# A change to a kernel

A Trainium2 kernel in raw Bass. Each change is traced through the code before it is run; then its result is given, and at the end why.

## The inputs

From the reference program:

~~~python
kernel_name = 'mk_adaln_attn_ffn_d1_seqx_r8_e28fe4'
~~~

The reference program's inputs, by name, type and shape:

~~~text
x: float32 [8, 128, 512]
itok_B_3_7: int32 [8]
itok_B_0_23: int32 [8]
L0_cond_weight: float32 [8, 512, 512]
L0_attn_wq: float32 [512, 512]
L0_attn_wk: float32 [128, 512]
L0_attn_wv: float32 [128, 512]
L0_attn_wo: float32 [512, 512]
L0_cond2_W: float32 [512, 512]
L0_cond2_b: float32 [512]
L0_cond2_lora_As: float32 [32, 512, 16]
L0_cond2_lora_Bs: float32 [32, 16, 512]
L0_ffn_gate_q: int32 [1376, 512]
L0_ffn_gate_scale: float32 [1376]
L0_ffn_gate_A: float32 [512, 32]
L0_ffn_gate_B: float32 [32, 1376]
L0_ffn_up_q: int32 [1376, 512]
L0_ffn_up_scale: float32 [1376]
L0_ffn_up_A: float32 [512, 32]
L0_ffn_up_B: float32 [32, 1376]
L0_ffn_down_q: int32 [512, 1376]
L0_ffn_down_scale: float32 [512]
L0_ffn_down_A: float32 [1376, 32]
L0_ffn_down_B: float32 [32, 512]
~~~

## The kernel

This version passes the check below. Parts that the changes do not touch are left out, as marked.

~~~python
from contextlib import ExitStack
import concourse.bass as bass
from concourse import mybir
ALU = mybir.AluOpType
ACT = mybir.ActivationFunctionType
AX_X = mybir.AxisListType.X
F32 = mybir.dt.float32
F32R = mybir.dt.float32r
BF16 = mybir.dt.bfloat16
I32 = mybir.dt.int32
P = 128
H = 512
KB = H // P
B, S = 8, 128
HALVES = 2
NB = B // HALVES
T = NB * S
NH, NKV, HD = 32, 8, 16
GROUPS = NH // NKV
PAIRS = NKV // 2
QK_SCALE = HD ** -0.5
ADAPTERS, SLOTS, R2 = 8, 32, 16
R = 32
I_TILES = 11
IP = I_TILES * P
PROJ = 6
Q_ZERO, Q_STEP, LR_SCALE, LORA_SCALE = 7.5, 0.005, 0.02, 2.0
D_CHUNKS = (I_TILES + 1) // 2
W_CHUNKS = I_TILES + D_CHUNKS
U_CHUNKS = W_CHUNKS - I_TILES % 2
PROJ_BANK = (4, 5, 6, 7, 0, 2)
ROT = 1 + GROUPS
S_BANK = (4, 5, 3)
ST_BANK = (6, 7)
LATE = D_CHUNKS - 3
ORDER = [x for s in range(8 * NB) for x in [("scores", s)] + ([("max", s // 8 - 1)] if s > 8 and s % 8 == 1 else [])]
ORDER.append(("max", NB - 1))
LEAD = 14
ON = NB - 1 + GROUPS
ST_ORDER = [0, 2, 4, 6, 1, 3, 5, 7]
MASKED = -1e30
REC = 0
EVACUATE_AT = 4
NORMALISE_AT = 1
SPLIT_AT = 2
SHIFT_AT = 6
RECIPROCALS_AT = (25, 26, 27, 28, 32, 33, 34, 35)
VALUES_AT = (0, 2)
WARM = (8, 12, 12, 3, 2, 10)
def adaln_attn_ffn(nc, xT, ids, cond_w, proj_w, wo_w, c2_w, c2_b, c2_A, c2_B, gu_q, dn_q, scales,
                   gA, uA, gB, uB, dA, dB, rope_tab, causal, eye, key_rows, head_cols, out):
    with ExitStack() as ctx:
        def sb(name, shape, dt):
            return ctx.enter_context(nc.sbuf_tensor(name, shape, dt))
        def sem(name):
            return ctx.enter_context(nc.semaphore(name))
        bank = [ctx.enter_context(nc.psum_tensor(f"bank{k}", [P, T], F32)) for k in range(8)]
        projw = sb("projw", [P, 2, KB, PROJ * P], F32R)
        wow = sb("wow", [P, 2, KB, H], F32R)
        guA = sb("guA", [P, 2, KB, 4, R], F32R)
        guB = sb("guB", [P, 2, IP], F32R)
        dnA = sb("dnA", [P, I_TILES, 4, R], F32R)
        dnB = sb("dnB", [P, H], F32R)
        headsel = sb("headsel", [NH, NKV, P], F32R)
        rope = sb("rope", [P, 2, S], F32)
# ... lines 66 to 76 left out
        with nc.sbuf_tensor("qlm0", [P, GROUPS, T], F32R) as qlm0:
# ... lines 78 to 90 left out
        with nc.sbuf_tensor("rawp", [P, KB, PROJ * P], F32) as raw_proj:
# ... lines 92 to 105 left out
        raw_w2 = stage_flat[:, 0:2048].rearrange("p (k n) -> p k n", k=KB)
        raw_wo = stage_flat[:, 2048:4096].rearrange("p (k n) -> p k n", k=KB)
        raw_B = stage_flat[:, 2048:2048 + IP]
        raw_dB = stage_flat[:, 2048 + IP:2048 + IP + H]
        raw_dA = stage_flat[:, 2048 + IP:2048 + IP + I_TILES * R].rearrange("p (n r) -> p n r", r=R)
        raw_guA = stage_flat[:, 2048:3072].rearrange("p (w k c r) -> p w k c r", w=2, k=KB, c=4)
        U_SLOT = (2, 3, 6, 7)
        R_SLOT = (2, 4, 5, 6, 7)
        kdup = (slots[:, 3, :], nrm[:, 1, :])
        qlm = (qlm0[:, :, :], wf[:, :, :].rearrange("p a n -> p (a n)").rearrange("p (j n) -> p j n", j=GROUPS))
        def hid(n, part):
            if n < 4:
                return xcf[:, 1024 * n + 512 * part:1024 * n + 512 * part + 512]
            at = (1024 * (n - 4) if n < 8 else 8192 + 1024 * (n - 8)) + 512 * part
            return arena[:, at:at + 512]
        def f(ap):
            return ap.bitcast(F32)
        def wi(m):
            return (m + 2) % 4
        wi_uses = [len([m for m in range(W_CHUNKS) if wi(m) == s]) for s in range(4)]
        def wait_convert(eng, i, m):
            s = wi(m)
            eng.wait_ge(s_wi[s], 16 * (i * wi_uses[s] + m // 4 + 1))
            if 2 <= m < I_TILES + 2:
                eng.wait_ge(s_gu, i * I_TILES + m - 1)
            elif m >= I_TILES + 2:
                eng.wait_ge(s_dn, i * D_CHUNKS + m - I_TILES - 1)
        s_wi = [sem(f"s_wi{n}") for n in range(4)]
# ... lines 134 to 136 left out
        s_x = [sem(f"s_xin{n}") for n in range(NB)]
        s_ids = sem("s_ids")
        s_rawp = [sem(f"s_rawp{n}") for n in range(KB)]
        s_condb = sem("s_condb")
        s_w2raw = sem("s_w2raw")
        s_raw = [sem(f"s_raw{n}") for n in range(4)]
        s_c2 = sem("s_c2")
        s_zeros = sem("s_zeros")
        s_la = sem("s_la")
        s_lb = sem("s_lb")
        s_reshi = sem("s_reshi")
        s_reslo = sem("s_reslo")
        s_w2lo = sem("s_w2lo")
        s_w2hi = sem("s_w2hi")
        s_wf = sem("s_wf")
        s_wfu = sem("s_wfu")
        s_hlo = sem("s_hlo")
        s_t = sem("s_t")
        s_y = sem("s_y")
        s_out = [sem(f"s_out{n}") for n in range(HALVES)]
        s_const = sem("s_const")
        s_projhi = sem("s_projhi")
        s_cond = sem("s_cond")
        s_xchi = sem("s_xchi")
        s_rope = sem("s_rope")
# ... lines 162 to 189 left out
        s_alo = sem("s_alo")
        s_p = sem("s_p")
        s_x1lo = sem("s_x1lo")
        s_init = sem("s_init")
# ... lines 194 to 219 left out
        def _(sp):
            def load_adapter(i, b):
                a = sp.value_load(ids_sb[0:1, i * NB + b:i * NB + b + 1], min_val=0, max_val=ADAPTERS - 1)
                sp.dma_start(adapter[b], cond_w[bass.ds(a, 1)].rearrange("a p n -> p (a n)")).then_inc(s_wc[b], 16)
            def load_x(i):
                for b in range(NB):
                    sp.dma_start(xres[:, :, S * b:S * b + S], xT[i, :, :, S * b:S * b + S]).then_inc(s_x[b], 16)
# ... lines 227 to 229 left out
            for i in range(HALVES):
# ... lines 231 to 246 left out
                for b in range(NB):
                    a = sp.value_load(ids_sb[0:1, B + i * NB + b:B + i * NB + b + 1], min_val=0, max_val=SLOTS - 1)
                    sp.dma_start(loraA[:, b, :, :].rearrange("p k r -> p (k r)"),
                                 c2_A[bass.ds(a, 1)].rearrange("a p n -> p (a n)")).then_inc(s_la, 16)
                    sp.dma_start(loraB[32 * b:32 * b + R2, :],
                                 c2_B[bass.ds(a, 1)].rearrange("a r n -> r (a n)")).then_inc(s_lb, 16)
                def load_w2():
                    sp.wait_ge(s_ST, (i + 1) * 8 * NB)
                    sp.dma_start(stage_flat[:, 0:2048], c2_w).then_inc(s_w2raw, 16)
                if i:
                    load_w2()
                else:
                    for r, parts in enumerate([[(0, gB), (IP, dB)], [(0, uB), (IP, dA)], [(0, gA), (512, uA)]]):
                        sp.wait_ge(s_reshi, (1, 3, 7)[r])
                        sp.wait_ge(s_reslo, (1, 3, 5)[r])
                        for at, src in parts:
                            sp.dma_start(stage_flat[:, 2048 + at:2048 + at + src.shape[1]],
                                         src).then_inc(s_raw[r + 1], 16)
                    load_w2()
                    sp.wait_ge(s_reshi, 8)
                    sp.wait_ge(s_reslo, 6)
                for m in range(W_CHUNKS):
                    s = wi(m)
                    if m < 2:
                        sp.wait_ge(s_condb, i * (NB - 1) + 2)
                    elif m < 4:
                        sp.wait_ge(s_w2lo, i * KB + KB)
                        sp.wait_ge(s_w2hi, i * KB + KB)
                    else:
                        sp.wait_ge(s_wf, i * W_CHUNKS + m - 3)
                        sp.wait_ge(s_wfu, i * U_CHUNKS + m - 3)
                    n = 512 if m == W_CHUNKS - 1 and I_TILES % 2 else 1024
                    src = gu_q[m] if m < I_TILES else dn_q[m - I_TILES, :, 0:n]
                    sp.dma_start(stage[:, s, 0:n].bitcast(I32), src).then_inc(s_wi[s], 16)
                if i + 1 < HALVES:
# ... lines 282 to 298 left out
        def _(act):
# ... lines 300 to 303 left out
            def project_hi(k):
                act.wait_ge(s_rawp[k], 16)
                nc.scalar.activation(projw[:, 0, k, :], raw_proj[:, k, :], ACT.Copy).then_inc(s_projhi, 1)
            def resident_hi(r):
                act.wait_ge(s_raw[r], 16 if r == 0 else 32)
                if r == 0:
                    nc.scalar.activation(wow[:, 0, :, :], raw_wo, ACT.Copy).then_inc(s_reshi, 1)
                elif r == 1:
                    nc.scalar.activation(guB[:, 0, :], raw_B, ACT.Copy).then_inc(s_reshi, 1)
                    nc.scalar.activation(dnB[:, :], raw_dB, ACT.Copy).then_inc(s_reshi, 1)
                elif r == 2:
                    nc.scalar.activation(guB[:, 1, :], raw_B, ACT.Copy).then_inc(s_reshi, 1)
                    for c in (0, 1, 3):
                        nc.scalar.activation(dnA[:, :, c, :], raw_dA, ACT.Copy).then_inc(s_reshi, 1)
                else:
                    nc.scalar.activation(guA[:, :, :, :, :], raw_guA, ACT.Copy).then_inc(s_reshi, 1)
            for i in range(HALVES):
                if i == 0:
                    project_hi(0)
                for k in range(KB):
                    act.wait_ge(s_cond, i * KB + k + 1)
                    nc.scalar.activation(xc[:, 0, k, :], bank[k][:, :], ACT.Copy).then_inc(s_xchi, 1)
                if i == 0:
                    for k in range(1, KB):
                        project_hi(k)
                    act.wait_ge(s_const, 16 * 7)
                def k_hi(t):
                    act.wait_ge(s_kdup[t], 32 * (i + 1))
                    nc.scalar.activation(khi[64:128, t, :], kdup[t][64:128, :], ACT.Copy).then_inc(s_khi, 1)
                def k_masked(t):
                    act.wait_ge(s_klo, i * 2 + t + 1)
                    for g in range(4):
                        nc.scalar.activation(khl[:, 4 * t + g, :], kdup[t], ACT.Copy,
                                             scale=keyrow[:, g:g + 1]).then_inc(s_km, 1)
                def q_hi(j):
                    act.wait_ge(s_rope, i * GROUPS + j + 1)
                    if i == 0 and j == 0:
                        act.wait_ge(s_projlo, KB)
                    for t in range(2):
                        for r in (t, 1 - t):
                            nc.scalar.activation(qhh[64 * r:64 * r + 64, t, j, :], slots[64 * t:64 * t + 64, 4 + j, :],
                                                 ACT.Copy).then_inc(s_qhi, 1)
# ... lines 346 to 354 left out
                def copy_shift(b):
                    act.wait_ge(s_shift, i * NB + b + 1)
                    nc.scalar.activation(qlm[1][64:64 + NH, :, S * b:S * b + S],
                                         f(qlm[0][64:64 + NH, :, S * b:S * b + S]), ACT.Copy).then_inc(s_shift2, 1)
                def evacuate(b):
                    act.wait_ge(s_pused, i * 8 + 2 * b + 2)
                    if b:
                        act.wait_ge(s_on, i * (NB - 1) + b)
                    nc.scalar.activation(pv[:, :], bank[0][:, :], ACT.Copy).then_inc(s_pv, 1)
                def attention_hi(b):
                    act.wait_ge(s_on, i * (NB - 1) + b + 1)
                    nc.scalar.activation(att[:, 0, :, S * b:S * b + S],
                                         nrm[:, b % 2, :].rearrange("p (j n) -> p j n", j=GROUPS),
                                         ACT.Copy).then_inc(s_ahi, 1)
                copy_shift(0)
                for b in range(NB):
                    for n in range(NKV):
                        if b and n == EVACUATE_AT:
                            evacuate(b - 1)
                        if b > 1 and n == SPLIT_AT:
                            attention_hi(b - 2)
                        act.wait_ge(s_ST, i * 32 + 8 * b + n + 1)
                        if b:
                            act.wait_ge(s_pused, i * 8 + 2 * b - (1 if n < 4 else 0))
                        nc.scalar.activation(slots[:, n, :], bank[ST_BANK[n % 2]][:, :], ACT.Exp,
                                             scale=QK_SCALE).then_inc(s_exp, 1)
                        if n == SHIFT_AT and b + 1 < NB:
                            copy_shift(b + 1)
                    if i == 0 and b < 3:
                        resident_hi(b)
                attention_hi(NB - 2)
                b = NB - 1
                for j in range(GROUPS):
                    act.wait_ge(s_onlast, i * GROUPS + j + 1)
                    nc.scalar.activation(att[:, 0, j, S * b:S * b + S], nrm[:, b % 2, S * j:S * j + S],
                                         ACT.Copy).then_inc(s_ahi, 1)
                act.wait_ge(s_w2raw, i * 16 + 16)
                for k in range(KB):
                    nc.scalar.activation(w2[:, 0, k, :], raw_w2[:, k, :], ACT.Copy).then_inc(s_w2hi, 1)
                for k in range(KB):
                    act.wait_ge(s_x1, i * KB + k + 1)
                    nc.scalar.activation(x1[:, 0, k, :], xres[:, k, :], ACT.Copy).then_inc(s_x1hi, 1)
                if i == 0:
                    resident_hi(3)
                def convert(m):
                    if m == W_CHUNKS - 1 and I_TILES % 2:
                        return
                    wait_convert(act, i, m)
                    nc.scalar.activation(wf[:, m % 2, 512:1024], stage[:, wi(m), 512:1024].bitcast(I32), ACT.Copy,
                                         bias=-Q_ZERO).then_inc(s_wfu, 1)
                for k in range(KB):
                    act.wait_ge(s_c2, i * KB + k + 1)
                    nc.scalar.activation(xb[:, 0, k, :], bank[k][:, :], ACT.Identity,
                                         bias=bias2[:, k:k + 1]).then_inc(s_xbhi, 1)
                convert(0)
                convert(1)
                def tanh(n):
                    act.wait_ge(s_g, i * I_TILES + n + 1)
                    nc.scalar.activation(slots[:, 4 + n % 2, :], slots[:, n % 2, :], ACT.Tanh,
                                         scale=0.5).then_inc(s_th, 1)
                def hidden_hi(n):
                    act.wait_ge(s_h, i * I_TILES + n + 1)
                    nc.scalar.activation(hid(n, 0), slots[:, U_SLOT[n % 4], :], ACT.Copy).then_inc(s_hhi, 1)
# ... lines 418 to 436 left out
                for m in range(I_TILES + 2, W_CHUNKS):
                    convert(m)
        @block.gpsimd
        def _(pool):
            nc.gpsimd.memset(vpad[:, :, :, :], 0.0).then_inc(s_zeros, 1)
            nc.gpsimd.memset(ones2[:, :, :], 0.0).then_inc(s_zeros, 1)
            nc.gpsimd.memset(lorah[:, :], 0.0).then_inc(s_zeros, 1)
            nc.gpsimd.memset(loraB[:, :], 0.0).then_inc(s_zeros, 1)
            pool.wait_ge(s_zeros, 4)
            nc.gpsimd.memset(ones2[:, 0, 0:16], 1.0).then_inc(s_zeros, 1)
            nc.gpsimd.memset(ones2[:, 1, 16:32], 1.0).then_inc(s_zeros, 1)
            pool.wait_ge(s_const, 16 * 7)
            def resident_lo(r):
                sub = nc.gpsimd.tensor_tensor
                pool.wait_ge(s_reshi, (1, 3, 7, 8)[r])
                if r == 0:
                    sub(wow[:, 1, :, :], raw_wo, f(wow[:, 0, :, :]), ALU.subtract).then_inc(s_reslo, 1)
                elif r == 1:
                    pool.wait_ge(s_p, 16)
                    sub(guB[96:128, 0, :], raw_B[96:128], f(guB[96:128, 0, :]), ALU.subtract).then_inc(s_reslo, 1)
                    sub(dnB[96:128, :], raw_dB[96:128], f(dnB[96:128, :]), ALU.subtract).then_inc(s_reslo, 1)
                    pool.wait_ge(s_reslo, 3)
                elif r == 2:
                    pool.wait_ge(s_p, 24)
                    sub(guB[96:128, 1, :], raw_B[96:128], f(guB[96:128, 1, :]), ALU.subtract).then_inc(s_reslo, 1)
                    pool.wait_ge(s_reslo, 4)
                    sub(dnA[:, :, 2, :], raw_dA, f(dnA[:, :, 0, :]), ALU.subtract).then_inc(s_reslo, 1)
                else:
                    sub(guA[:, :, :, 2, :], raw_guA[:, :, :, 2, :], f(guA[:, :, :, 0, :]), ALU.subtract).then_inc(s_reslo, 1)
            for i in range(HALVES):
                def rotate(t):
                    x, sw = slots[:, R_SLOT[t], :], slots[:, t % 2, :]
                    pool.wait_ge(s_sw, i * ROT + t + 1)
                    sw3 = sw.rearrange("p (b n) -> p b n", b=NB)
                    sin = rope[:, 1:2, :].broadcast_to([P, NB, S])
                    nc.gpsimd.tensor_tensor(sw3, sw3, sin, ALU.mult).then_inc(s_sin, 1)
                    pool.wait_ge(s_sin, i * GROUPS + t)
                    pool.wait_ge(s_cos, i * ROT + t + 1)
                    nc.gpsimd.tensor_tensor(x, x, sw, ALU.add).then_inc(s_rope, 1)
                pool.wait_ge(s_init, 3)
                if i:
                    pool.wait_ge(s_dno, i * KB)
                for b in range(NB):
                    pool.dma_start(ksel[64:64 + NH, :, S * b:S * b + S], headsel[:, :, :]).then_inc(s_sel, 16)
                for t in range(1, ROT):
                    rotate(t)
                for t in range(2):
                    pool.wait_ge(s_km, i * 8 + 4 * t + 4)
                    pool.dma_start(ksel[0:64, 4 * t:4 * t + 4, :], khl[0:64, 4 * t:4 * t + 4, :]).then_inc(s_ksel[t], 16)
                def normalise(b):
                    pool.wait_ge(s_pv, i * (NB - 1) + b + 1)
                    pool.wait_ge(s_rec, i * 16 + 4 * b + 4)
                    nc.gpsimd.tensor_tensor(nrm[:, b % 2, :], pv[:, :], nrm[:, b % 2, :], ALU.mult).then_inc(s_on, 1)
                def attention_lo(b):
                    pool.wait_ge(s_ahi, i * ON + b + 1)
                    nc.gpsimd.tensor_tensor(att[:, 1, :, S * b:S * b + S],
                                            nrm[:, b % 2, :].rearrange("p (j n) -> p j n", j=GROUPS),
                                            f(att[:, 0, :, S * b:S * b + S]), ALU.subtract).then_inc(s_alo, 1)
                for b in range(NB):
                    for n in range(NKV):
                        if b > 1 and n == NORMALISE_AT:
                            normalise(b - 2)
                        if b > 1 and n == SPLIT_AT + 1:
                            attention_lo(b - 2)
                        pool.wait_ge(s_exp, i * 32 + 8 * b + n + 1)
                        p = slots[:, n, :].rearrange("p (j q) -> p j q", j=GROUPS)
                        nc.gpsimd.affine_select(out=p, in_=p, compare_op=ALU.is_ge, fill=0.0, base=0,
                                                pattern=[[0, GROUPS], [1, S]],
                                                channel_multiplier=-1).then_inc(s_p, 1)
                    if i == 0 and b < 3:
                        resident_lo(b)
                normalise(NB - 2)
                attention_lo(NB - 2)
                b = NB - 1
                for j in range(GROUPS):
                    pool.wait_ge(s_ahi, i * ON + b + j + 1)
                    nc.gpsimd.tensor_tensor(att[:, 1, j, S * b:S * b + S], nrm[:, b % 2, S * j:S * j + S],
                                            f(att[:, 0, j, S * b:S * b + S]), ALU.subtract).then_inc(s_alo, 1)
                for k in range(KB):
                    pool.wait_ge(s_w2hi, i * KB + k + 1)
                    nc.gpsimd.tensor_tensor(w2[:, 1, k, :], raw_w2[:, k, :], f(w2[:, 0, k, :]),
                                            ALU.subtract).then_inc(s_w2lo, 1)
                for k in range(KB):
                    pool.wait_ge(s_x1hi, i * KB + k + 1)
                    nc.gpsimd.tensor_tensor(x1[:, 1, k, :], xres[:, k, :], f(x1[:, 0, k, :]),
                                            ALU.subtract).then_inc(s_x1lo, 1)
                if i == 0:
                    resident_lo(3)
                for n in range(I_TILES):
                    pool.wait_ge(s_hhi, i * I_TILES + n + 1)
                    nc.gpsimd.tensor_tensor(hid(n, 1), slots[:, U_SLOT[n % 4], :], f(hid(n, 0)),
                                            ALU.subtract).then_inc(s_hlo, 1)
        @block.vector
        def _(dve):
            dve.wait_ge(s_const, 16 * 7)
            nc.vector.tensor_scalar(scale[:, :], scale[:, :], Q_STEP, None, ALU.mult).then_inc(s_init, 1)
            nc.vector.tensor_copy(eyeb[:, :], eyef[:, :]).then_inc(s_init, 1)
            nc.vector.tensor_reduce(headrow[:, :], eyef[0:NH, 0:NH].rearrange("h (g j) -> h g j", j=GROUPS),
                                    AX_X, ALU.max).then_inc(s_headrow, 1)
            dve.wait_ge(s_headrow, 1)
            nc.vector.tensor_copy(headsel[:, :, :], headrow[:, :].rearrange("h (g o) -> h g o", o=1)
                                  .broadcast_to([NH, NKV, P])).then_inc(s_init, 1)
            def project_lo(k):
                dve.wait_ge(s_projhi, k + 1)
                nc.vector.tensor_tensor(projw[:, 1, k, :], raw_proj[:, k, :], f(projw[:, 0, k, :]),
                                        ALU.subtract).then_inc(s_projlo, 1)
            for i in range(HALVES):
                if i == 0:
                    project_lo(0)
                for k in range(KB):
                    dve.wait_ge(s_xchi, i * KB + k + 1)
                    nc.vector.tensor_tensor(xc[:, 1, k, :], bank[k][:, :], f(xc[:, 0, k, :]),
                                            ALU.subtract).then_inc(s_xclo, 1)
                if i == 0:
                    for k in range(1, KB):
                        project_lo(k)
                def rotate(t):
                    ps = bank[PROJ_BANK[t]]
                    dve.wait_ge(s_proj, i * PROJ + t + 1)
                    if t == 2:
                        dve.wait_ge(s_krope, i + 1)
                    if t >= 3:
                        dve.wait_ge(s_rope, i * GROUPS + t - 2)
                    nc.vector.stream_shuffle(slots[:, t % 2, :], ps[:, :],
                                             [16 * (p // 16) + (p + 8) % 16 for p in range(32)]).then_inc(s_sw, 1)
                    cos = rope[:, 0:1, :].broadcast_to([P, NB, S])
                    nc.vector.tensor_tensor(slots[:, R_SLOT[t], :].rearrange("p (b n) -> p b n", b=NB),
                                            ps[:, :].rearrange("p (b n) -> p b n", b=NB), cos,
                                            ALU.mult).then_inc(s_cos, 1)
                def rotate_k():
                    x, sw = slots[:, R_SLOT[0], :], slots[:, 0, :]
                    sw3 = sw.rearrange("p (b n) -> p b n", b=NB)
                    dve.wait_ge(s_sw, i * ROT + 1)
                    nc.vector.tensor_tensor(sw3, sw3, rope[:, 1:2, :].broadcast_to([P, NB, S]),
                                            ALU.mult).then_inc(s_ksin, 1)
                    dve.wait_ge(s_ksin, i + 1)
                    dve.wait_ge(s_cos, i * ROT + 1)
                    nc.vector.tensor_tensor(x, x, sw, ALU.add).then_inc(s_krope, 1)
                def k_lo(t):
                    dve.wait_ge(s_khi, i * 2 + t + 1)
                    nc.vector.tensor_tensor(kdup[t][64:128, :], kdup[t][64:128, :], f(khi[64:128, t, :]),
                                            ALU.subtract).then_inc(s_klo, 1)
                def q_lo(j):
                    dve.wait_ge(s_qhi, i * 16 + 4 * j + 3)
                    for t in range(2):
                        nc.vector.tensor_tensor(qlm[t][0:64, j, :], slots[64 * t:64 * t + 64, 4 + j, :],
                                                f(qhh[64 * t:64 * t + 64, t, j, :]), ALU.subtract).then_inc(s_qlo, 1)
                def maxima(s):
                    b, j, t = s // 8, s % 8 // 2, s % 2
                    at = S_BANK[ORDER.index(("scores", s)) % 3]
                    dve.wait_ge(s_S, i * 32 + s + 1)
                    nc.vector.tensor_reduce(mx[:, b % 2, 4 * t:4 * t + 4, j],
                                            bank[at][:, :].rearrange("p (g k) -> p g k", g=4),
                                            AX_X, ALU.max).then_inc(s_max, 1)
                def store_shift(b):
                    dve.wait_ge(s_mT, i * NB + b + 1)
                    at = S_BANK[ORDER.index(("max", b)) % 3]
                    mt = bank[at][0:NH, 0:S].rearrange("h (o q) -> h o q", o=1).broadcast_to([NH, GROUPS, S])
                    sel = headcol[:, :].rearrange("h (j o) -> h j o", o=1).broadcast_to([NH, GROUPS, S])
                    nc.vector.tensor_tensor(qlm[0][64:64 + NH, :, S * b:S * b + S], mt, sel,
                                            ALU.mult).then_inc(s_shift, 1)
                def reciprocal(b, j):
                    if j == 0:
                        dve.wait_ge(s_pused, i * 8 + 2 * b + 2)
                        if b >= 2:
                            dve.wait_ge(s_alo, i * ON + b - 1)
                    nc.vector.reciprocal(nrm[:, b % 2, S * j:S * j + S], bank[1 + b % 2][:, S * j:S * j + S]).then_inc(s_rec, 1)
                rotate(0)
                rotate_k()
# ... lines 606 to 611 left out
                def read(n):
                    kind, at = ORDER[n]
                    (maxima if kind == "scores" else store_shift)(at)
                q_lo(0)
                read(0)
# ... lines 617 to 629 left out
                for c in range(2):
                    nc.vector.tensor_copy(vp[:, :, :, c, 16 * c:16 * c + 16], vt[:, :, :, c, :]).then_inc(s_v, 1)
                todo = [(b, j) for b in range(NB - 1) for j in range(GROUPS)]
                for n in range(11, len(ORDER)):
                    read(n)
                    if n in RECIPROCALS_AT:
                        reciprocal(*todo.pop(0))
                for b, j in todo:
                    reciprocal(b, j)
                b = NB - 1
                for j in range(GROUPS):
                    reciprocal(b, j)
                    dve.wait_ge(s_rec, i * 16 + 4 * b + j + 1)
                    nc.vector.tensor_tensor(nrm[:, b % 2, S * j:S * j + S], bank[0][:, S * j:S * j + S],
                                            nrm[:, b % 2, S * j:S * j + S], ALU.mult).then_inc(s_onlast, 1)
                for k in range(KB):
                    dve.wait_ge(s_wo, i * KB + k + 1)
                    nc.vector.tensor_tensor(xres[:, k, :], bank[4 + k][:, :], xres[:, k, :],
                                            ALU.add).then_inc(s_x1, 1)
                for b in range(NB):
                    dve.wait_ge(s_lh, i * NB + b + 1)
                    nc.vector.tensor_scalar(lorah[32 * b:32 * b + R2, S * b:S * b + S],
                                            bank[4][32 * b:32 * b + R2, 0:S], LORA_SCALE, None,
                                            ALU.mult).then_inc(s_lhs, 1)
                for k in range(KB):
                    dve.wait_ge(s_xbhi, i * KB + k + 1)
                    nc.vector.scalar_tensor_tensor(out=xb[:, 1, k, :], in0=bank[k][:, :], scalar=bias2[:, k:k + 1],
                                                   in1=f(xb[:, 0, k, :]), op0=ALU.add,
                                                   op1=ALU.subtract).then_inc(s_xblo, 1)
                def low_rank(k, w, ps):
                    dve.wait_ge(s_zp, i * 3 + k + 1)
                    nc.vector.tensor_copy(z[:, w, :], ps[:, :]).then_inc(s_zhi, 1)
                    dve.wait_ge(s_zhi, i * 3 + k + 1)
                    nc.vector.tensor_tensor(z[R:2 * R, w, :], ps[R:2 * R, :], f(z[R:2 * R, w, :]),
                                            ALU.subtract).then_inc(s_z, 1)
                def convert(m):
                    wait_convert(dve, i, m)
                    nc.vector.tensor_scalar(wf[:, m % 2, 0:512], stage[:, wi(m), 0:512].bitcast(I32), -Q_ZERO, None,
                                            ALU.add).then_inc(s_wf, 1)
                def hidden(n):
                    g, u, th = slots[:, n % 2, :], slots[:, U_SLOT[n % 4], :], slots[:, 4 + n % 2, :]
                    dve.wait_ge(s_th, i * I_TILES + n + 1)
                    nc.vector.scalar_tensor_tensor(out=th, in0=th, scalar=1.0, in1=g, op0=ALU.add,
                                                   op1=ALU.mult).then_inc(s_h1, 1)
                    dve.wait_ge(s_h1, i * I_TILES + n + 1)
                    dve.wait_ge(s_u, i * I_TILES + n + 1)
                    nc.vector.scalar_tensor_tensor(out=u, in0=th, scalar=0.5, in1=u, op0=ALU.mult,
                                                   op1=ALU.mult).then_inc(s_h, 1)
                convert(0)
# ... lines 679 to 681 left out
                for n in range(I_TILES):
# ... lines 683 to 685 left out
                    dve.wait_ge(s_tgu, i * 2 * I_TILES + 2 * n + 1)
                    nc.vector.scalar_tensor_tensor(out=g, in0=gl[:, :], scalar=LR_SCALE, in1=g, op0=ALU.mult,
                                                   op1=ALU.add).then_inc(s_g, 1)
                    dve.wait_ge(s_tgu, i * 2 * I_TILES + 2 * n + 2)
                    nc.vector.scalar_tensor_tensor(out=u, in0=ul[:, :], scalar=LR_SCALE, in1=u, op0=ALU.mult,
                                                   op1=ALU.add).then_inc(s_u, 1)
                    if n:
# ... lines 693 to 699 left out
                for k in range(KB):
                    dve.wait_ge(s_dl, i * KB + k + 1)
                    nc.vector.scalar_tensor_tensor(out=slots[:, k, :], in0=bank[k][:, :], scalar=LR_SCALE,
                                                   in1=xres[:, k, :], op0=ALU.mult, op1=ALU.add).then_inc(s_t, 1)
                for k in range(KB):
                    dve.wait_ge(s_t, i * KB + k + 1)
                    dve.wait_ge(s_dno, i * KB + k + 1)
                    nc.vector.scalar_tensor_tensor(out=slots[:, k, :], in0=bank[4 + k][:, :],
                                                   scalar=scale[:, 2 * I_TILES + k:2 * I_TILES + k + 1],
                                                   in1=slots[:, k, :], op0=ALU.mult, op1=ALU.add).then_inc(s_y, 1)
        @block.tensor
        def _(pe):
            mm = nc.tensor.matmul
            def split3(ps, whi, wlo, xhi, xlo, start, stop):
                mm(ps, whi, xhi, start=start, stop=False)
                mm(ps, whi, xlo, start=False, stop=False)
                return mm(ps, wlo, xhi, start=False, stop=stop)
            def keep_warm(n, k):
                for _ in range(n):
                    mm(bank[k][:, :], eyeb[:, :], maskq[:, :], start=True, stop=True)
            pe.wait_ge(s_init, 3)
            keep_warm(WARM[0], 0)
            for i in range(HALVES):
# ... lines 723 to 737 left out
                def project(t, k):
                    last = split3(bank[PROJ_BANK[t]][:, :], projw[:, 0, k, P * t:P * t + P],
                                  projw[:, 1, k, P * t:P * t + P], xc[:, 0, k, :], xc[:, 1, k, :],
                                  k == 0, k == KB - 1)
                    if k == KB - 1:
                        last.then_inc(s_proj, 1)
# ... lines 744 to 751 left out
                def bank_read(n):
                    if n >= 3:
                        kind, at = ORDER[n - 3]
                        if kind == "scores":
                            pe.wait_ge(s_max, i * 32 + at + 1)
                        else:
                            pe.wait_ge(s_shift, i * NB + at + 1)
                    elif n == 0:
                        pe.wait_ge(s_cos, i * ROT + 2)
                def scores(s):
                    b, j, t = s // 8, s % 8 // 2, s % 2
                    n = ORDER.index(("scores", s))
                    ps = bank[S_BANK[n % 3]]
                    if b == 0:
                        pe.wait_ge(s_km, i * 8 + 4 * t + 4)
                        pe.wait_ge(s_qhi, i * 16 + 4 * j + 2 * t + 2)
                    bank_read(n)
                    mm(ps[:, :], eyeb[:, :], maskq[:, :], start=True, stop=False)
                    mm(ps[:, :], qhh[:, t, j, S * b:S * b + S], khl[:, 4 * t:4 * t + 4, S * b:S * b + S],
                       start=False, stop=True).then_inc(s_S, 1)
                def turn_max(b):
                    n = ORDER.index(("max", b))
                    bank_read(n)
                    pe.wait_ge(s_max, i * 32 + 8 * b + 8)
                    nc.tensor.transpose(bank[S_BANK[n % 3]][0:NH, 0:S],
                                        mx[:, b % 2, :, :].rearrange("p g j -> p (g j)"),
                                        eyef[:, :]).then_inc(s_mT, 1)
                def scores_turned(s):
# ... lines 780 to 785 left out
                    if s % 8 == 0:
                        pe.wait_ge(s_shift, i * NB + b + 1)
                    if g // 4 and ST_ORDER.index(4) == s % 8:
                        pe.wait_ge(s_shift2, i * NB + b + 1)
                    if s >= 2:
# ... lines 791 to 795 left out
                def values(b, c):
                    if b == 0:
                        pe.wait_ge(s_v, i * 2 + 2)
                    if c == 0 and b:
                        pe.wait_ge(s_pv, i * (NB - 1) + b)
                    if c == 0 and b > 1:
                        pe.wait_ge(s_rec, i * 16 + 4 * b - 4)
                    pe.wait_ge(s_p, i * 32 + 8 * b + 4 * c + 4)
                    for m in range(PAIRS):
                        mm(bank[0][32 * m:32 * m + 32, :], vpad[:, b, 2 * m + c, :], slots[:, 4 * c + m, :],
                           start=(c == 0), stop=(c == 1), tile_position=(0, 32 * m))
                    for m in range(PAIRS):
                        last = mm(bank[1 + b % 2][32 * m:32 * m + 32, :], ones2[:, c, :], slots[:, 4 * c + m, :],
                                  start=(c == 0), stop=(c == 1), tile_position=(0, 32 * m))
                    last.then_inc(s_pused, 1)
# ... lines 811 to 826 left out
                def issue(n):
                    kind, at = ORDER[n]
                    (scores if kind == "scores" else turn_max)(at)
                for n in range(8, 11):
                    issue(n)
                issued = 11
                for s in range(8 * NB):
                    b, n = s // 8, s % 8
                    scores_turned(s)
                    while issued < min(LEAD + s + 1 + s // 8, len(ORDER)):
                        issue(issued)
                        issued += 1
                    for c in range(2):
                        if b and n == VALUES_AT[c]:
                            values(b - 1, c)
                for c in range(2):
                    values(NB - 1, c)
                keep_warm(WARM[5], 3)
                if i == 0:
                    pe.wait_ge(s_reslo, 1)
                for j in range(GROUPS):
                    pe.wait_ge(s_alo, i * ON + NB + j)
                    for o in range(KB):
                        last = split3(bank[4 + o][:, :], wow[:, 0, j, P * o:P * o + P], wow[:, 1, j, P * o:P * o + P],
                                      att[:, 0, j, :], att[:, 1, j, :], j == 0, j == GROUPS - 1)
                        if j == GROUPS - 1:
                            last.then_inc(s_wo, 1)
                for k in range(KB):
                    pe.wait_ge(s_w2lo, i * KB + k + 1)
                    pe.wait_ge(s_x1lo, i * KB + k + 1)
                    if k == KB - 1:
                        pe.wait_ge(s_la, (i + 1) * 16 * NB)
# ... lines 859 to 861 left out
                                          xres[:, kk, S * b:S * b + S], start=(kk == 0), stop=(kk == KB - 1),
                                          tile_position=(0, 32 * b))
                            last.then_inc(s_lh, 1)
                    for o in range(KB):
                        split3(bank[o][:, :], w2[:, 0, k, P * o:P * o + P], w2[:, 1, k, P * o:P * o + P],
                               x1[:, 0, k, :], x1[:, 1, k, :], k == 0, False)
                pe.wait_ge(s_lb, (i + 1) * 16 * NB)
                pe.wait_ge(s_lhs, i * NB + NB)
                for o in range(KB):
                    mm(bank[o][:, :], loraB[:, P * o:P * o + P], lorah[:, :], start=False,
                       stop=True).then_inc(s_c2, 1)
                if i == 0:
                    pe.wait_ge(s_reslo, 6)
                for k in range(KB):
                    pe.wait_ge(s_xblo, i * KB + k + 1)
                    for w in range(2):
                        wt = guA[:, w, k, :, :].rearrange("p c r -> p (c r)")
                        mm(bank[5 + w][:, :], wt, xb[:, 0, k, :], start=(k == 0), stop=False)
                        last = mm(bank[5 + w][:, :], wt, xb[:, 1, k, :], start=False, stop=(k == KB - 1))
                        if k == KB - 1:
                            last.then_inc(s_zp, 1)
                for n in range(I_TILES):
                    ps = [bank[4 * (n % 2) + c] for c in range(4)]
                    if n >= 2:
                        pe.wait_ge(s_u, i * I_TILES + n - 1)
# ... lines 887 to 895 left out
                    for w in range(2):
                        last = mm(ps[2 + w][:, :], guB[:, w, P * n:P * n + P], z[:, w, :], start=True, stop=True)
                    last.then_inc(s_gu, 1)
                pe.wait_ge(s_u, i * I_TILES + I_TILES - 1)
                for c in range(D_CHUNKS):
                    m = I_TILES + c
                    if c == LATE:
                        pe.wait_ge(s_hlo, (i + 1) * I_TILES)
                        for n in range(I_TILES):
                            wt = dnA[:, n, :, :].rearrange("p c r -> p (c r)")
                            mm(bank[0][:, :], wt, hid(n, 0), start=(n == 0), stop=False)
                            last = mm(bank[0][:, :], wt, hid(n, 1), start=False, stop=(n == I_TILES - 1))
                        last.then_inc(s_zp, 1)
                    if c == LATE + 1:
                        pe.wait_ge(s_z, i * 3 + 3)
                        for o in range(KB):
                            mm(bank[o][:, :], dnB[:, P * o:P * o + P], z[:, 0, :], start=True,
                               stop=True).then_inc(s_dl, 1)
                    pe.wait_ge(s_wf, i * W_CHUNKS + m + 1)
# ... lines 915 to 925 left out
def kernel(**inputs):
# ... lines 927 to 931 left out
    def blocks(w):
        return w.reshape(-1, P, w.shape[1]).transpose(1, 0, 2).reshape(P, -1)
    def pad(w, axis):
        n = IP - w.shape[axis]
        return np.pad(w, [(0, n if d == axis else 0) for d in range(w.ndim)])
    arrays = {}
    arrays["xT"] = a["x"].reshape(HALVES, T, KB, P).transpose(0, 3, 2, 1)
# ... lines 939 to 959 left out
    arrays["gA"] = blocks(np.tile(a["L0_ffn_gate_A"], (1, 4)))
    arrays["uA"] = blocks(np.tile(a["L0_ffn_up_A"], (1, 4)))
    arrays["gB"] = np.tile(pad(a["L0_ffn_gate_B"], 1), (4, 1))
    arrays["uB"] = np.tile(pad(a["L0_ffn_up_B"], 1), (4, 1))
    arrays["dA"] = blocks(pad(a["L0_ffn_down_A"], 0))
    arrays["dB"] = np.tile(a["L0_ffn_down_B"], (4, 1))
# ... lines 966 to 968 left out
    arrays["rope_tab"] = np.tile(np.stack([np.cos(angle), np.sin(angle) * sign], 1), (P // HD, 1, 1)).astype(np.float32)
    q, k = np.arange(S)[:, None], np.arange(S)[None, :]
    arrays["causal"] = np.tile(np.where(k <= q, 0.0, MASKED), (1, NB)).astype(ml_dtypes.bfloat16)
# ... lines 972 to 976 left out
    for name, v in arrays.items():
        v = np.ascontiguousarray(v)
        ins[f"in_{name}_dram"] = v
        aps[name] = nc.dram_tensor(f"in_{name}_dram", v.shape, mybir.dt.from_np(v.dtype), kind="ExternalInput").ap()
    out = nc.dram_tensor("out_0_dram", (HALVES, P, KB, T), F32, kind="ExternalOutput").ap()
# ... lines 982 to 986 left out
~~~

## The check

Each version is built for the chip and then run in the instruction-level simulator with its race detector on. The run must end, and the outputs must be finite and agree with the reference within bounds. A version can fail by a data race, a semaphore race, a deadlock, NaN or inf, wrong values, a read of memory that it has not written, or a refusal by the build. The simulator fills memory that was never written with NaN and refuses most reads of bytes that still belong to an earlier tile.

## Change 1, to the kernel above

~~~diff
--- before.py
+++ after.py
@@ -44,7 +44,7 @@
 NORMALISE_AT = 1
 SPLIT_AT = 2
 SHIFT_AT = 6
-RECIPROCALS_AT = (25, 26, 27, 28, 32, 33, 34, 35)
+RECIPROCALS_AT = (28, 29, 30, 31)
 VALUES_AT = (0, 2)
 WARM = (8, 12, 12, 3, 2, 10)
 def adaln_attn_ffn(nc, xT, ids, cond_w, proj_w, wo_w, c2_w, c2_b, c2_A, c2_B, gu_q, dn_q, scales,
@@ -146,6 +146,7 @@
         s_lb = sem("s_lb")
         s_reshi = sem("s_reshi")
         s_reslo = sem("s_reslo")
+        s_wolo = sem("s_wolo")
         s_w2lo = sem("s_w2lo")
         s_w2hi = sem("s_w2hi")
         s_wf = sem("s_wf")
@@ -258,13 +259,16 @@
                 else:
                     for r, parts in enumerate([[(0, gB), (IP, dB)], [(0, uB), (IP, dA)], [(0, gA), (512, uA)]]):
                         sp.wait_ge(s_reshi, (1, 3, 7)[r])
-                        sp.wait_ge(s_reslo, (1, 3, 5)[r])
+                        if r:
+                            sp.wait_ge(s_reslo, 2 * r)
+                        else:
+                            sp.wait_ge(s_wolo, 1)
                         for at, src in parts:
                             sp.dma_start(stage_flat[:, 2048 + at:2048 + at + src.shape[1]],
                                          src).then_inc(s_raw[r + 1], 16)
                     load_w2()
                     sp.wait_ge(s_reshi, 8)
-                    sp.wait_ge(s_reslo, 6)
+                    sp.wait_ge(s_reslo, 5)
                 for m in range(W_CHUNKS):
                     s = wi(m)
                     if m < 2:
@@ -326,6 +330,7 @@
                 if i == 0:
                     for k in range(1, KB):
                         project_hi(k)
+                    resident_hi(0)
                     act.wait_ge(s_const, 16 * 7)
                 def k_hi(t):
                     act.wait_ge(s_kdup[t], 32 * (i + 1))
@@ -380,14 +385,14 @@
                                              scale=QK_SCALE).then_inc(s_exp, 1)
                         if n == SHIFT_AT and b + 1 < NB:
                             copy_shift(b + 1)
-                    if i == 0 and b < 3:
-                        resident_hi(b)
                 attention_hi(NB - 2)
                 b = NB - 1
                 for j in range(GROUPS):
                     act.wait_ge(s_onlast, i * GROUPS + j + 1)
                     nc.scalar.activation(att[:, 0, j, S * b:S * b + S], nrm[:, b % 2, S * j:S * j + S],
                                          ACT.Copy).then_inc(s_ahi, 1)
+                if i == 0:
+                    resident_hi(1)
                 act.wait_ge(s_w2raw, i * 16 + 16)
                 for k in range(KB):
                     nc.scalar.activation(w2[:, 0, k, :], raw_w2[:, k, :], ACT.Copy).then_inc(s_w2hi, 1)
@@ -395,6 +400,7 @@
                     act.wait_ge(s_x1, i * KB + k + 1)
                     nc.scalar.activation(x1[:, 0, k, :], xres[:, k, :], ACT.Copy).then_inc(s_x1hi, 1)
                 if i == 0:
+                    resident_hi(2)
                     resident_hi(3)
                 def convert(m):
                     if m == W_CHUNKS - 1 and I_TILES % 2:
@@ -446,23 +452,8 @@
             nc.gpsimd.memset(ones2[:, 0, 0:16], 1.0).then_inc(s_zeros, 1)
             nc.gpsimd.memset(ones2[:, 1, 16:32], 1.0).then_inc(s_zeros, 1)
             pool.wait_ge(s_const, 16 * 7)
-            def resident_lo(r):
-                sub = nc.gpsimd.tensor_tensor
-                pool.wait_ge(s_reshi, (1, 3, 7, 8)[r])
-                if r == 0:
-                    sub(wow[:, 1, :, :], raw_wo, f(wow[:, 0, :, :]), ALU.subtract).then_inc(s_reslo, 1)
-                elif r == 1:
-                    pool.wait_ge(s_p, 16)
-                    sub(guB[96:128, 0, :], raw_B[96:128], f(guB[96:128, 0, :]), ALU.subtract).then_inc(s_reslo, 1)
-                    sub(dnB[96:128, :], raw_dB[96:128], f(dnB[96:128, :]), ALU.subtract).then_inc(s_reslo, 1)
-                    pool.wait_ge(s_reslo, 3)
-                elif r == 2:
-                    pool.wait_ge(s_p, 24)
-                    sub(guB[96:128, 1, :], raw_B[96:128], f(guB[96:128, 1, :]), ALU.subtract).then_inc(s_reslo, 1)
-                    pool.wait_ge(s_reslo, 4)
-                    sub(dnA[:, :, 2, :], raw_dA, f(dnA[:, :, 0, :]), ALU.subtract).then_inc(s_reslo, 1)
-                else:
-                    sub(guA[:, :, :, 2, :], raw_guA[:, :, :, 2, :], f(guA[:, :, :, 0, :]), ALU.subtract).then_inc(s_reslo, 1)
+            pool.wait_ge(s_reshi, 1)
+            nc.gpsimd.tensor_tensor(wow[:, 1, :, :], raw_wo, f(wow[:, 0, :, :]), ALU.subtract).then_inc(s_wolo, 1)
             for i in range(HALVES):
                 def rotate(t):
                     x, sw = slots[:, R_SLOT[t], :], slots[:, t % 2, :]
@@ -503,8 +494,6 @@
                         nc.gpsimd.affine_select(out=p, in_=p, compare_op=ALU.is_ge, fill=0.0, base=0,
                                                 pattern=[[0, GROUPS], [1, S]],
                                                 channel_multiplier=-1).then_inc(s_p, 1)
-                    if i == 0 and b < 3:
-                        resident_lo(b)
                 normalise(NB - 2)
                 attention_lo(NB - 2)
                 b = NB - 1
@@ -520,8 +509,6 @@
                     pool.wait_ge(s_x1hi, i * KB + k + 1)
                     nc.gpsimd.tensor_tensor(x1[:, 1, k, :], xres[:, k, :], f(x1[:, 0, k, :]),
                                             ALU.subtract).then_inc(s_x1lo, 1)
-                if i == 0:
-                    resident_lo(3)
                 for n in range(I_TILES):
                     pool.wait_ge(s_hhi, i * I_TILES + n + 1)
                     nc.gpsimd.tensor_tensor(hid(n, 1), slots[:, U_SLOT[n % 4], :], f(hid(n, 0)),
@@ -536,6 +523,18 @@
             dve.wait_ge(s_headrow, 1)
             nc.vector.tensor_copy(headsel[:, :, :], headrow[:, :].rearrange("h (g o) -> h g o", o=1)
                                   .broadcast_to([NH, NKV, P])).then_inc(s_init, 1)
+            def resident_lo(r):
+                sub = nc.vector.tensor_tensor
+                dve.wait_ge(s_reshi, (1, 3, 7, 8)[r])
+                if r == 3:
+                    sub(guA[:, :, :, 2, :], raw_guA[:, :, :, 2, :], f(guA[:, :, :, 0, :]),
+                        ALU.subtract).then_inc(s_reslo, 1)
+                    return
+                sub(guB[96:128, r - 1, :], raw_B[96:128], f(guB[96:128, r - 1, :]), ALU.subtract).then_inc(s_reslo, 1)
+                if r == 1:
+                    sub(dnB[96:128, :], raw_dB[96:128], f(dnB[96:128, :]), ALU.subtract).then_inc(s_reslo, 1)
+                else:
+                    sub(dnA[:, :, 2, :], raw_dA, f(dnA[:, :, 0, :]), ALU.subtract).then_inc(s_reslo, 1)
             def project_lo(k):
                 dve.wait_ge(s_projhi, k + 1)
                 nc.vector.tensor_tensor(projw[:, 1, k, :], raw_proj[:, k, :], f(projw[:, 0, k, :]),
@@ -642,10 +641,15 @@
                     dve.wait_ge(s_rec, i * 16 + 4 * b + j + 1)
                     nc.vector.tensor_tensor(nrm[:, b % 2, S * j:S * j + S], bank[0][:, S * j:S * j + S],
                                             nrm[:, b % 2, S * j:S * j + S], ALU.mult).then_inc(s_onlast, 1)
+                if i == 0:
+                    resident_lo(1)
                 for k in range(KB):
                     dve.wait_ge(s_wo, i * KB + k + 1)
                     nc.vector.tensor_tensor(xres[:, k, :], bank[4 + k][:, :], xres[:, k, :],
                                             ALU.add).then_inc(s_x1, 1)
+                if i == 0:
+                    resident_lo(2)
+                    resident_lo(3)
                 for b in range(NB):
                     dve.wait_ge(s_lh, i * NB + b + 1)
                     nc.vector.tensor_scalar(lorah[32 * b:32 * b + R2, S * b:S * b + S],
@@ -843,7 +847,7 @@
                     values(NB - 1, c)
                 keep_warm(WARM[5], 3)
                 if i == 0:
-                    pe.wait_ge(s_reslo, 1)
+                    pe.wait_ge(s_wolo, 1)
                 for j in range(GROUPS):
                     pe.wait_ge(s_alo, i * ON + NB + j)
                     for o in range(KB):
@@ -871,7 +875,7 @@
                     mm(bank[o][:, :], loraB[:, P * o:P * o + P], lorah[:, :], start=False,
                        stop=True).then_inc(s_c2, 1)
                 if i == 0:
-                    pe.wait_ge(s_reslo, 6)
+                    pe.wait_ge(s_reslo, 5)
                 for k in range(KB):
                     pe.wait_ge(s_xblo, i * KB + k + 1)
                     for w in range(2):
~~~

### Trace

1. The diff, hunk by hunk.
 - `RECIPROCALS_AT` shrinks from eight positions to (28, 29, 30, 31), which touches `nrm`, banks 1 and 2, and `s_rec`.
 - A new semaphore `s_wolo` is added.
 - SP: round r=0 now waits on `s_wolo` 1, rounds 1 and 2 on `s_reslo` 2 and 4, and after `load_w2()` on 5.
 - ACT: `resident_hi(0)` moves ahead of the k and q work, `resident_hi(1)` after the last attention copies, and `resident_hi(2)` after the x1 copies, next to 3.
 - Pool: `resident_lo` is removed, and the `wow` subtract moves in front of the half loop, on `s_wolo`.
 - DVE: it gains `resident_lo(1..3)` on `guB`, `dnB`, `dnA`, `guA`, with 1 before the `s_wo` adds and 2 and 3 after them.
 - PE: it waits on `s_wolo` 1 and `s_reslo` 5.

2. Does the reciprocal schedule still let every engine move? `ORDER` holds 32 scores and 4 maxima. The maxima sit at indices 10, 19, 28 and 35, so its length is 36. `todo` has 12 entries. Four pop at reads 28 to 31, all for b=0, and eight run after the loop.
 - First: `reciprocal(0, 0)` waits `s_pused` 2. `values(0, ·)` is issued at s=8 and s=10. At s=10 PE has issued min(14+10+1+1, 36) = 26 reads, and none of those needs a read past 22, so DVE does not block PE before then.
 - Middle: reads 29 to 31 need issues up to index 31. At s=16 the limit is 14+17+2 = 33, so they are issued. `normalise(0)` wants `s_rec` 4, reached after read 31. `evacuate(1)` then gets `s_on` 1.
 - Last: at s=19 the limit is 36 and everything is issued. DVE leaves its loop after read 35, and `reciprocal(1, ·)` brings `s_rec` to 8. That serves `normalise(1)` and `values(3, 0)`, whose wait is 4*3-4 = 8. `reciprocal(2, 0)` wants `s_pused` 6 and `s_alo` 1. `values(2, ·)` needs only `s_rec` 4 and `s_pv` 2. The printed waits contain no cycle here. The remaining waits of `scores_turned` are left out.

3. Do the new counts add up? `s_reslo`: r=1 gives 2 (`guB`, `dnB`), r=2 gives 2 (`guB`, `dnA`), r=3 gives 1. That is 5 in total, matching the new 5, and the waits 2 and 4 match the ends of rounds 1 and 2. `s_reshi`: r=0 gives 1, r=1 gives 2 (total 3), r=2 gives 1+3 (total 7), r=3 gives 1 (total 8). The tuples match. `s_wolo` has one increment and needs 1. All increments of `s_reslo` come from one engine. The counts close.

4. Are the moved subtracts legal and ordered? On Vector, `guB[96:128, ...]`, `raw_B[96:128]` and the output all start at partition 96, so both SBUF inputs share a quadrant. The `dnA` and `guA` operands all start at 0. Each `resident_lo(r)` waits `s_reshi`, incremented by the ACT copy that wrote the high part. That copy waited on `s_raw[r]`, so the DMA data reaches the reader through the same chain. The removed `s_p` waits belonged to Pool's own sequence, and these subtracts read nothing Pool wrote. This place closes.

5. Does the early `resident_hi(0)` have its data? It waits `s_raw[0]` 16. The DMA for `raw_wo` is in left-out lines, so its gate cannot be read. The Pool subtract waits `s_reshi` 1, and SP overwrites `stage_flat[:, 2048:...]` only after `s_reshi` 1 and `s_wolo` 1. No printed line contradicts this.

6. Can round 1 finish? SP issues `gB` and `dB` on `s_raw[1]` after `s_wolo`. ACT reaches `resident_hi(1)` after `act.wait_ge(s_onlast, i * GROUPS + j + 1)`, and DVE has issued those four products before its own `resident_lo(1)`. `s_reshi` becomes 3 and DVE brings `s_reslo` to 2. SP passes r=1 and issues `uB` and `dA` on `s_raw[2]`.

7. Can round 2 start? SP next executes r=2: `sp.wait_ge(s_reshi, (1, 3, 7)[r])`, that is 7. The value is 3. The missing 4 come only from `resident_hi(2)`. In the new ACT order, after `resident_hi(1)` stands `act.wait_ge(s_w2raw, i * 16 + 16)`, that is 16. Then come four `w2` copies, four x1 copies, and only then `resident_hi(2)`. Who increments `s_w2raw`? It is `load_w2()`: `sp.dma_start(stage_flat[:, 0:2048], c2_w).then_inc(s_w2raw, 16)`.

8. Where does SP call `load_w2()` for i=0? In the `else` branch, after the whole `for r, parts` loop, so behind the r=2 wait. The `if i:` call belongs to the second half only. SP's program is sequential and cannot reach the DMA while it stands on `s_reshi` 7. Hence SP waits for ACT's `resident_hi(2)`, and ACT waits for SP's `load_w2()`.

9. Could another increment of `s_w2raw` in a left-out line break the cycle? ACT's target is `i * 16 + 16`, one DMA of 16 per half, and `load_w2` supplies exactly that in both halves. An extra unseen one would let `w2` copies run before their data, and nothing printed suggests it. In the version before, `resident_hi(2)` ran at the end of b=2, ahead of the `s_w2raw` wait, so SP could finish all rounds and load `w2`.

10. What do the others do then? PE finishes the `wow` products, then stops at `s_w2lo` 1, since Pool waits `s_w2hi` 1. DVE does its four `s_wo` adds and stops in `resident_lo(2)` at `s_reshi` 7. Pool stands at `s_w2hi`. All five queues stand still with no DMA left that would raise a waited semaphore.

11. Could anything fail first? The wait values of the attention phase close in step 2, and the new subtracts in step 4. The only unseen piece is the gate of `raw_wo`. Were it gated on something ACT does later, the run would stop earlier, again as a deadlock. No unordered pair of accesses was found in the printed part.

12. Weighing. The cycle of steps 7 and 8 lies in the first half, depends on no timing, and involves only printed lines: SP at `s_reshi` 7 before `load_w2()`, ACT at `s_w2raw` 16 before `resident_hi(2)`. It is certain on every schedule. The forecast is a hang, with SP, ACT, Pool, PE and DVE all waiting.

Verdict before the run: it deadlocks (chance of passing: 2 in 100).

### Result

The version deadlocked.

~~~text
DeadlockException: Deadlock detected!
simulate(): machine quiescent with 41 timeline(s) still parked — deadlock:
  core 0 I-1256: parked on SemWait { wait: SyncWait { sync_type: semaphore, id: 133, ant_name: Some("s_w2hi"), wait_mode: sem_ge_imm, wait_value: Some(1), wait_reg: None }, receive_overhead_ns: 35 }
  core 0 I-1628: parked on SemWait { wait: SyncWait { sync_type: semaphore, id: 129, ant_name: Some("s_reshi"), wait_mode: sem_ge_imm, wait_value: Some(7), wait_reg: None }, receive_overhead_ns: 7 }
[cut]
~~~

## Trying a fix

Steps 7 and 8 found this: `s_w2hi` at 1 is Pool's wait, and `s_reshi` at 7 belongs to SP or DVE; the cut hides the rest. The `w2` load must precede SP's wait for 7; moving it keeps ACT's new order.

~~~diff
--- before.py
+++ after.py
@@ -259,4 +259,6 @@
                 else:
                     for r, parts in enumerate([[(0, gB), (IP, dB)], [(0, uB), (IP, dA)], [(0, gA), (512, uA)]]):
+                        if r == 2:
+                            load_w2()
                         sp.wait_ge(s_reshi, (1, 3, 7)[r])
                         if r:
@@ -267,5 +269,4 @@
                             sp.dma_start(stage_flat[:, 2048 + at:2048 + at + src.shape[1]],
                                          src).then_inc(s_raw[r + 1], 16)
-                    load_w2()
                     sp.wait_ge(s_reshi, 8)
                     sp.wait_ge(s_reslo, 5)
~~~

SP now issues the `w2` load after round 1, so ACT passes 16, finishes the x1 copies and raises `s_reshi` to 7. DVE then brings `s_reslo` to 4, and the last round follows. The load writes columns 0 to 2047, clear of the rounds' region from column 2048 on, still behind `s_ST` 32. Its count stays one per half. A race in later phases or left-out lines remains the smaller risk. Chance of passing: 88 in 100.

The patched version passed the check.

The pass confirms the cure in the simulator, with no second fault behind it; the patched version was not run on a chip. "must precede" is too strong: `resident_hi(2)` could instead go before ACT's `s_w2raw` wait, at the price of the change's ACT order. `s_reshi` 3 already follows the last attention products, so `load_w2()`'s `s_ST` wait holds back no later round.

## Why change 1 failed

The rule comes from the code: a queue runs in program order, so a wait on one queue may not stand ahead of the increment that another queue needs before it can satisfy that wait. In the kernel before the change, `resident_hi(2)` ran after batch 2, ahead of the `s_w2raw` wait, and this protected the late `load_w2()`. A chip would hang as well (not run); the Trainium skill's hang page names unsatisfiable semaphore waits as a cause.

The trace in hindsight. The forecast was right. Steps 7 and 8 decided it, and step 10 placed Pool at `s_w2hi`, as the message shows. Steps 2, 5 and 9 leaned on left-out lines: other waits of `scores_turned`, the gate of `raw_wo`, and a possible unseen increment of `s_w2raw`. The deadlock settles the last. The patched version's pass settles, for the simulator, that the shorter `RECIPROCALS_AT` and the early `resident_hi(0)` block nothing. The trace named no second fault, and none showed. Two uses of "only" were false without touching the verdict: in step 2, `values(2, ·)` also waits for `s_p`, at 20 and 24 in the first half, and in step 11 the gate of `raw_wo` was not the only unseen piece, since step 2 had itself set aside left-out waits of `scores_turned`.

To carry over. When an instruction that raises a semaphore is moved later on one engine's queue, list the waits it now stands behind, and check that no queue producing those values first waits, directly or through a further queue, for the moved instruction's increments.
